# A change to a kernel

A Trainium2 kernel in Tile for eight cores. Each change is traced through the code before it is run; then its result is given, and at the end why.

## The inputs

From the reference program:

~~~python
kernel_name = 'mk_xattn_seq_d2_seqx_r8_cdd753'
~~~

The reference program's inputs, by name, type and shape, before any split over the cores:

~~~text
x: bfloat16 [8, 128, 256]
ctx_2048: bfloat16 [8, 128, 256]
L0_xattn_ln1_w: bfloat16 [256]
L0_xattn_ln1_b: bfloat16 [256]
L0_xattn_ln2_w: bfloat16 [256]
L0_xattn_ln2_b: bfloat16 [256]
L0_xattn_maa_x: bfloat16 [256]
L0_xattn_maa_w1: bfloat16 [256, 160]
L0_xattn_maa_w2: bfloat16 [5, 32, 256]
L0_xattn_maa_stack: bfloat16 [5, 256]
L0_xattn_time_decay: bfloat16 [256]
L0_xattn_decay_w1: bfloat16 [256, 64]
L0_xattn_decay_w2: bfloat16 [64, 256]
L0_xattn_faaaa: bfloat16 [32, 8]
L0_xattn_Wr: bfloat16 [256, 256]
L0_xattn_Wk: bfloat16 [256, 256]
L0_xattn_Wv: bfloat16 [256, 256]
L0_xattn_Wg: bfloat16 [256, 256]
L0_xattn_Wo: bfloat16 [256, 256]
L0_xattn_gn_w: bfloat16 [256]
L0_xattn_gn_b: bfloat16 [256]
L0_xattn_ffn_maa_k: bfloat16 [256]
L0_xattn_ffn_maa_r: bfloat16 [256]
L0_xattn_ffn_Wk: bfloat16 [256, 256]
L0_xattn_ffn_Wr: bfloat16 [256, 256]
L0_xattn_ffn_Wv: bfloat16 [256, 256]
L1_xattn_Wqkv0: bfloat16 [3072, 128]
L1_xattn_Wqkv1: bfloat16 [3072, 128]
L1_xattn_Winj0: bfloat16 [3072, 128]
L1_xattn_Winj1: bfloat16 [3072, 128]
L1_xattn_Wo: bfloat16 [128, 1024]
L1_xattn_bo: bfloat16 [128]
L1_xattn_r_w_bias: bfloat16 [16, 64]
~~~

## The kernel

This version passes the check below.

~~~python
from concourse import mybir
import concourse.bass as bass
from concourse.masks import make_identity
AF = mybir.ActivationFunctionType
ALU = mybir.AluOpType
AX = mybir.AxisListType
BF = mybir.dt.bfloat16
FH = mybir.dt.float16
F32 = mybir.dt.float32
ET = mybir.EngineType
def input_shard_spec():
    c = ("core_a", "core_b", "hbm")
    return {"x": (c, None, None), "ctx_2048": (c, None, None)}
def kernel(tc, ins, outs):
    with tc.sbuf_pool(name="sb", bufs=1) as sb, tc.psum_pool(name="ps", bufs=1) as ps:
        with tc.manual_schedule(engines={ET.PE, ET.Activation, ET.DVE, ET.Pool, ET.SP}):
            _body(tc, ins, outs, sb, ps)
def _body(tc, ins, outs, sb, ps):
    nc = tc.nc
    ins = {k: v[tuple(slice(None) for _ in v.shape)] for k, v in ins.items()}
    P0 = "L0_xattn_"
    P1 = "L1_xattn_"
    V, A, G, PE, SP = nc.vector, nc.scalar, nc.gpsimd, nc.tensor, nc.sync
    def T(shape, dt, name):
        return sb.tile(shape, dt, name=name)
    def bank(i, name, shape=None, dt=F32):
        shape = shape or (128, 512)
        return ps.tile(list(shape), dt, name=name, tag=f"b{i}")
    def mm(o, l, r, start=False, stop=False):
        PE.matmul(o, l, r, start=start, stop=stop, skip_group_check=True)
    def mms(lst, start=True, stop=True):
        n = len(lst)
        for i, (o, l, r) in enumerate(lst):
            mm(o, l, r, start and i == 0, stop and i == n - 1)
    def v2(ap):
        return ap.rearrange("p (a t) -> p a t", a=2)
    xin = ins["x"][0]
    ctx = ins["ctx_2048"][0]
    def load_vec(eng, name, src, n, dt=BF):
        t = T([128, n], dt, name)
        with nc.allow_non_contiguous_dma(reason="small vector"):
            eng.dma_start(out=t[:], in_=src.rearrange("(a p) -> p a", p=128))
        return t
    def load_T(name, src):
        r, c = src.shape
        t = T([128, c // 128, r], BF, name)
        SP.dma_start_transpose(t[:], src)
        return t
    dmy = T([128, 512], BF, "dmy")
    V.memset(dmy[:], 0.0)
    def fill(t, n, cols=512):
        for _ in range(n):
            mm(t[:, 0:cols], dmy[:, 0:128], dmy[:, 0:cols], True, True)
    A.preload_act_table(AF.Abs_reciprocal_sqrt)
    idf = T([128, 128], F32, "idf")
    make_identity(nc, idf[:])
    x = T([128, 256], BF, "x")
    SP.dma_start(out=x[:], in_=xin)
    mw1 = T([128, 2, 160], BF, "mw1")
    A.dma_start(out=mw1[:], in_=ins[P0 + "maa_w1"].rearrange("(a p) c -> p a c", p=128))
    ln1w = load_vec(SP, "ln1w", ins[P0 + "ln1_w"], 2)
    ln1b = load_vec(A, "ln1b", ins[P0 + "ln1_b"], 2)
    mxf = load_vec(G, "mxf", ins[P0 + "maa_x"], 2, F32)
    prev = T([128, 2, 2], BF, "prev")
    with nc.allow_non_contiguous_dma(reason="small vector"):
        SP.dma_start(out=prev[:], in_=ctx[0:2].rearrange("r (a p) -> p r a", p=128))
    w2f = T([128, 256], BF, "w2f")
    G.dma_start(out=w2f[:], in_=ins[P0 + "maa_w2"][0:4].flatten_outer_dims())
    eps = T([128, 1], F32, "eps")
    V.memset(eps[:], 1e-5)
    xB = T([128, 128], FH, "xB")
    V.memset(xB[:], 0.0)
    V.memset(xB[32:33, :], 1.0)
    hsel = T([128, 16], BF, "hsel")
    with nc.allow_low_precision(reason="exact 0/1"):
        V.tensor_reduce(hsel[:], idf[:].rearrange("p (h d) -> p h d", d=8), AX.X, ALU.add)
    blk = T([128, 128], BF, "blk")
    V.tensor_copy(blk[:].rearrange("p (h d) -> p h d", d=8), hsel[:, :, None].to_broadcast([128, 16, 8]))
    idb = T([128, 128], BF, "idb")
    V.tensor_copy(idb[:], idf[:])
    Cm = T([128, 128], BF, "Cm")
    ob = T([128, 128], BF, "ob")
    idh = T([128, 128], FH, "idh")
    V.tensor_copy(idh[:], idf[:])
    w2B = T([128, 5, 256], BF, "w2B")
    V.memset(w2B[:], 0.0)
    msk = T([128, 4], F32, "msk")
    V.tensor_reduce(msk[:], idf[:].rearrange("p (f c) -> p f c", f=4), AX.X, ALU.add)
    R = T([128, 1032], BF, "R")
    A.activation(R[:, 0:1024].rearrange("p (d m) -> p d m", d=8), blk[:, None, :].to_broadcast([128, 8, 128]), AF.Copy, scale=-0.125)
    sel = T([128, 8, 128], BF, "sel")
    A.activation(sel[:].rearrange("p d (h k) -> p d h k", k=8),
                 idb[:].rearrange("p (h d) -> p d h", d=8)[:, :, :, None].to_broadcast([128, 8, 16, 8]), AF.Copy)
    dw1 = T([128, 2, 128], BF, "dw1")
    dw2 = T([128, 256], BF, "dw2")
    Cx = T([128, 2, 257], BF, "Cx")
    V.memset(ob[:], 0.0078125)
    wext = [T([128, 4, 128], F32, f"wext{i}") for i in range(2)]
    for i in range(2):
        V.memset(wext[i][:, :, 0:1], 0.0)
    WvT = load_T("WvT", ins[P0 + "Wv"])
    WkT = load_T("WkT", ins[P0 + "Wk"])
    WrT = load_T("WrT", ins[P0 + "Wr"])
    WgT = load_T("WgT", ins[P0 + "Wg"])
    G.dma_start(out=w2B[0:32, 4, :], in_=ins[P0 + "maa_w2"][4])
    G.dma_start(out=w2B[32:33, :, :], in_=ins[P0 + "maa_stack"].rearrange("(o f) e -> o f e", o=1))
    with nc.allow_non_contiguous_dma(reason="small rows"):
        G.dma_start(out=dw1[:, :, 0:64], in_=ins[P0 + "decay_w1"].rearrange("(a p) c -> p a c", p=128))
    G.dma_start(out=dw2[0:64, :], in_=ins[P0 + "decay_w2"])
    tdec = load_vec(G, "tdec", ins[P0 + "time_decay"], 2)
    s0 = T([128, 2, 8], BF, "s0")
    with nc.allow_non_contiguous_dma(reason="state"):
        G.dma_start(out=s0[:], in_=ctx[2:10, :].flatten().rearrange("(T p d) -> p T d", p=128, d=8))
    uvec = load_vec(G, "uvec", ins[P0 + "faaaa"].flatten(), 2, F32)
    W1o = T([128, 1024], BF, "W1o")
    G.dma_start(out=W1o[:], in_=ins[P1 + "Wo"])
    ln2w = load_vec(G, "ln2w", ins[P0 + "ln2_w"], 2)
    ln2b = load_vec(G, "ln2b", ins[P0 + "ln2_b"], 2)
    gnw = load_vec(G, "gnw", ins[P0 + "gn_w"], 2, F32)
    gnb = load_vec(G, "gnb", ins[P0 + "gn_b"], 2, F32)
    u = T([128, 256], BF, "u")
    G.dma_start(out=u[:], in_=ctx)
    fmk = load_vec(G, "fmk", ins[P0 + "ffn_maa_k"], 2)
    def load_n(name, src):
        t = T([128, 2, 256], BF, name)
        SP.dma_start(out=t[:], in_=src.rearrange("(c p) e -> p c e", p=128))
        return t
    Won = load_n("Won", ins[P0 + "Wo"])
    Frn = load_n("Frn", ins[P0 + "ffn_Wr"])
    Fvn = load_n("Fvn", ins[P0 + "ffn_Wv"])
    FkT = load_T("FkT", ins[P0 + "ffn_Wk"])
    Wi = [load_T(f"Wi{c}", ins[P1 + f"Winj{c}"]) for c in range(2)]
    Wq = [load_T("Wq0", ins[P1 + "Wqkv0"]), T([128, 1, 3072], BF, "Wq1")]
    for lo, hi in ((0, 2048), (2048, 3072)):
        SP.dma_start_transpose(Wq[1][:, :, lo:hi], ins[P1 + "Wqkv1"][lo:hi])
    pt = bank(0, "pt")
    fill(pt, 8)
    st = T([128, 6], F32, "st")
    mv = T([128, 2], F32, "mv")
    rs = T([128, 1], F32, "rs")
    V.tensor_scalar(R[:].rearrange("p (d r) -> p d r", r=129)[:, :, 0:128].rearrange("p d (h e) -> p d h e", e=8)[:, :, :, 0],
                    hsel[:, None, :].to_broadcast([128, 8, 16]), 0.875, None, ALU.mult)
    V.bn_stats(st[:], x[:])
    V.bn_aggr(mv[:], st[:])
    A.activation(rs[:], mv[:, 1:2], AF.Abs_reciprocal_sqrt, bias=eps[:])
    bc = T([128, 128], BF, "bc")
    V.scalar_tensor_tensor(bc[:], blk[:], -0.125, idb[:], ALU.mult, ALU.add)
    xh = T([128, 256], FH, "xh")
    V.tensor_scalar(xh[:], x[:], mv[:, 0:1], rs[:], ALU.subtract, ALU.mult)
    V.memset(dw1[:, :, 64:128], 0.0)
    V.memset(dw2[64:128, :], 0.0)
    xe = T([128, 2, 130], FH, "xe")
    V.tensor_copy(xe[:, :, 1], prev[:, 1, :])
    mB = T([128, 2, 160], FH, "mB")
    A.preload_act_table(AF.Exp)
    for e in range(2):
        A.activation(mB[:, e, :], mw1[:, e, :], AF.Copy, scale=mxf[:, e:e + 1])
    nm = T([128, 1], F32, "nm")
    A.activation(nm[:], mv[:, 0:1], AF.Copy, scale=-1.0)
    xc = T([128, 256], FH, "xc")
    A.activation(xc[:], x[:], AF.Identity, bias=nm[:])
    mms([(pt[:, e * 128:(e + 1) * 128], xh[:, e * 128:(e + 1) * 128], idh[:]) for e in range(2)])
    for e in range(2):
        V.tensor_scalar(xe[:, e, 2:130], pt[:, e * 128:(e + 1) * 128], ln1w[:, e:e + 1], ln1b[:, e:e + 1], ALU.mult, ALU.add)
    cur = [xe[:, e, 2:130] for e in range(2)]
    sx = T([128, 2, 128], FH, "sx")
    V.tensor_tensor(sx[:], xe[:, :, 1:129], xe[:, :, 2:130], ALU.subtract)
    pl = bank(1, "pl")
    fill(pl, 3, 256)
    ln = [(pl[0:(128, 32)[o], o * 128:(o + 1) * 128], w_[:, e, o * 128:min(160, o * 128 + 128)], s_[e])
          for w_, s_ in ((mw1, cur), (mB, [sx[:, 0, :], sx[:, 1, :]])) for o in range(2) for e in range(2)]
    mms(ln)
    xA = T([128, 128], FH, "xA")
    A.activation(xA[:], pl[:, 0:128], AF.Tanh)
    A.activation(xB[0:32, :], pl[0:32, 128:256], AF.Tanh)
    w2A = T([128, 4, 256], BF, "w2A")
    for f in (1, 2, 0, 3):
        V.tensor_scalar(w2A[:, f, :], w2f[:], msk[:, f:f + 1], None, ALU.mult)
    V.tensor_scalar(Cm[:], idf[:], -0.0078125, None, ALU.add)
    V.memset(Cx[:].rearrange("p a b -> p (a b)")[:, 128:385], -0.001953125)
    V.memset(Cx[:, :, 256:257], 0.001953125)
    for c in range(2):
        V.tensor_scalar(Cx[:, c, c * 128:(c + 1) * 128], idf[:], 0.5, -0.001953125, ALU.mult, ALU.add)
    pw = bank(0, "pw")
    mms([(pw[:, 0:128], dw1[:, e, :], cur[e]) for e in range(2)], stop=False)
    def feat(pf, WT, src, start, stop):
        mms([(pf[:, o * 128:(o + 1) * 128], WT[:, e, o * 128:(o + 1) * 128], src[e]) for o in range(2) for e in range(2)], start, stop)
    xm = {}
    def pm_mm(f, b):
        pm = bank(b, f"pm{f}")
        l = []
        for e in range(2):
            o = pm[:, e * 128:(e + 1) * 128]
            if f < 4:
                l.append((o, w2A[:, f, e * 128:(e + 1) * 128], xA[:]))
            l.append((o, w2B[:, f, e * 128:(e + 1) * 128], xB[:]))
        mms(l)
        return pm
    def xm_tt(f, pm):
        t = T([128, 2, 128], FH, f"xm{f}")
        V.tensor_tensor(t[:], v2(pm[:, 0:256]), sx[:], ALU.mult)
        xm[f] = [t[:, e, :] for e in range(2)]
    pvT = bank(5, "pvT")
    feat(pvT, WvT, cur, True, False)
    pm1 = pm_mm(1, 2)
    pm2 = pm_mm(2, 3)
    pm0 = pm_mm(0, 4)
    pkT = bank(6, "pkT")
    feat(pkT, WkT, cur, True, False)
    xm_tt(1, pm1)
    xm_tt(2, pm2)
    xm_tt(0, pm0)
    mms([(pw[:, 0:128], dw1[:, e, :], xm[1][e]) for e in range(2)], start=False)
    dwT = T([128, 128], FH, "dwT")
    A.activation(dwT[:], pw[:, 0:128], AF.Tanh)
    pm3 = pm_mm(3, 2)
    xm_tt(3, pm3)
    ae = [T([128, 8, 128], BF, f"ae{i}") for i in range(2)]
    for i in range(2):
        V.tensor_copy(ae[i][:, :, 0], s0[:, i, :])
    feat(pvT, WvT, xm[2], False, True)
    vT = T([128, 2, 128], FH, "vT")
    A.copy(vT[:], v2(pvT[:, 0:256]))
    blkU = T([128, 2, 128], BF, "blkU")
    for i in range(2):
        A.activation(blkU[:, i, :], blk[:], AF.Copy, scale=uvec[:, i:i + 1])
    pm4 = pm_mm(4, 4)
    xm_tt(4, pm4)
    feat(pkT, WkT, xm[0], False, True)
    kT = T([128, 2, 128], FH, "kT")
    V.tensor_copy(kT[:], v2(pkT[:, 0:256]))
    pw2 = bank(1, "pw2")
    mms([(pw2[:, i * 128:(i + 1) * 128], dw2[:, i * 128:(i + 1) * 128], dwT[:]) for i in range(2)])
    e1 = T([128, 2, 128], F32, "e1")
    A.activation(e1[:, 0, :], pw2[:, 0:128], AF.Exp, bias=tdec[:, 0:1])
    def vexp(c, b):
        Ti, dh = c // 2, c % 2
        pv = bank(b, f"pv{c}")
        mms([(pv[:, d * 128:(d + 1) * 128], sel[:, dh * 4 + d, :], vT[:, Ti, :]) for d in range(4)])
        return pv
    pv0 = vexp(0, 0)
    A.activation(wext[0][:, :, 1:128], e1[:, 0:1, 0:127].to_broadcast([128, 4, 127]), AF.Exp, scale=-1.0)
    pv1 = vexp(1, 3)
    prT = bank(7, "prT")
    feat(prT, WrT, cur, True, False)
    feat(prT, WrT, xm[3], False, True)
    V.tensor_tensor(ae[0][:, 0:4, 1:128], pv0[:].rearrange("p (d t) -> p d t", d=4)[:, :, 0:127],
                    kT[:, 0:1, 0:127].to_broadcast([128, 4, 127]), ALU.mult)
    ve = {}
    def ve_copy(c, pv):
        ve[c] = T([128, 4, 128], BF, f"ve{c}")
        A.copy(ve[c][:], pv[:].rearrange("p (d t) -> p d t", d=4))
    def ae_tt(eng, c):
        Ti, dh = c // 2, c % 2
        eng.tensor_tensor(ae[Ti][:, dh * 4:dh * 4 + 4, 1:128], ve[c][:, :, 0:127],
                          kT[:, Ti:Ti + 1, 0:127].to_broadcast([128, 4, 127]), ALU.mult)
    ve_copy(1, pv1)
    pv2 = vexp(2, 5)
    pv3 = vexp(3, 0)
    rT = T([128, 2, 128], BF, "rT")
    A.copy(rT[:], v2(prT[:, 0:256]))
    ve_copy(2, pv2)
    A.activation(e1[:, 1, :], pw2[:, 128:256], AF.Exp, bias=tdec[:, 1:2])
    A.activation(wext[1][:, :, 1:128], e1[:, 1:2, 0:127].to_broadcast([128, 4, 127]), AF.Exp, scale=-1.0)
    S = {}
    pr = {}
    def scan(c):
        Ti, dh = c // 2, c % 2
        S[c] = T([128, 4, 128], BF, f"S{c}")
        V.tensor_tensor_scan(S[c][:].rearrange("p a b -> p (a b)"), wext[Ti][:].rearrange("p a b -> p (a b)"),
                             ae[Ti][:, dh * 4:dh * 4 + 4, :].rearrange("p a b -> p (a b)"), 0.0, ALU.mult, ALU.add)
    def prod(c):
        pr[c] = T([128, 4, 128], BF, f"pr{c}")
        V.tensor_tensor(pr[c][:], S[c][:], rT[:, c // 2:c // 2 + 1, :].to_broadcast([128, 4, 128]), ALU.mult)
    patt = [bank(6 + i, f"patt{i}") for i in range(2)]
    def red(c):
        Ti, dh = c // 2, c % 2
        for d in range(4):
            o = (dh * 4 + d) * 128
            mm(patt[Ti][:, 0:128], R[:, o:o + 128], pr[c][:, d, :], start=(dh == 0 and d == 0), stop=(c == 3 and d == 3))
    ae_tt(G, 1)
    ae_tt(G, 2)
    scan(0)
    prod(0)
    pg = bank(2, "pg")
    feat(pg, WgT, cur, True, False)
    feat(pg, WgT, xm[4], False, True)
    ve_copy(3, pv3)
    rk = T([128, 2, 128], BF, "rk")
    G.tensor_tensor(rk[:], rT[:], kT[:], ALU.mult)
    ae_tt(G, 3)
    th = T([128, 256], F32, "th")
    A.activation(th[:], pg[:, 0:256], AF.Tanh, scale=0.5)
    A.preload_act_table(AF.Abs_reciprocal_sqrt)
    scan(1)
    scan(2)
    prod(1)
    prod(2)
    pn = [bank((1, 5)[i], f"pn{i}") for i in range(2)]
    pwo = [bank((0, 3)[e], f"pwo{e}") for e in range(2)]
    fill(pn[0], 3)
    for e in range(2):
        mms([(pwo[e][:, 0:257], Won[:, c, e * 128:(e + 1) * 128], Cx[:, c, :]) for c in range(2)])
    def wT(pt_, Wn):
        mms([(pt_[:, (e * 2 + c) * 128:(e * 2 + c + 1) * 128], Wn[:, c, e * 128:(e + 1) * 128], idb[:]) for c in range(2) for e in range(2)])
    red(0)
    pc = bank(5, "pc")
    mms([(pc[:, i * 128:(i + 1) * 128], blkU[:, i, :], rk[:, i, :]) for i in range(2)])
    cx = T([128, 2, 128], FH, "cx")
    A.copy(cx[:], v2(pc[:, 0:256]))
    cv = T([128, 2, 128], BF, "cv")
    fmr = load_vec(G, "fmr", ins[P0 + "ffn_maa_r"], 2)
    G.tensor_tensor(cv[:], cx[:], vT[:], ALU.mult)
    fk1 = T([128, 2, 256], BF, "fk1")
    G.tensor_tensor(fk1[:], FkT[:], fmk[:, :, None].to_broadcast([128, 2, 256]), ALU.mult)
    xe2 = T([128, 2, 130], FH, "xe2")
    G.tensor_tensor(xe2[:, :, 1], prev[:, 0, :], ln2b[:], ALU.subtract)
    l2f = T([128, 2], F32, "l2f")
    G.tensor_copy(l2f[:], ln2w[:])
    rwf = load_vec(G, "rwf", ins[P1 + "r_w_bias"].flatten(), 8, F32)
    bof = load_vec(G, "bof", ins[P1 + "bo"], 1, F32)
    fill(pn[0], 2)
    red(1)
    red(2)
    mm(patt[0][:, 0:128], bc[:], cv[:, 0, :], stop=True)
    mm(patt[1][:, 0:128], bc[:], cv[:, 1, :])
    WoW = [T([128, 2, 257], FH, f"WoW{i}") for i in range(2)]
    def wow(i, e):
        A.activation(WoW[i][:, e, :], pwo[e][:, 0:257], AF.Copy, scale=(gnw, gnb)[i][:, e:e + 1])
    sq = T([128, 2, 128], BF, "sq")
    rg = T([128, 2, 128], F32, "rg")
    pgn = T([128, 2, 128], F32, "pgn")
    agT = T([128, 2, 128], FH, "agT")
    g2T = T([128, 2, 128], FH, "g2T")
    def proj_c(i, e, t):
        for o in range(2):
            mm(pxc[:, o * 128:(o + 1) * 128], WoW[i][:, e, o * 128:(o + 1) * 128], t, stop=(i == 0 and e == 1 and o == 1))
    def proj_x(i, e, t):
        mm(px1[:, 0:256], t, WoW[i][:, e, 0:256])
        mm(px1[:, 0:256], t, WoW[i][:, e, 256:257].to_broadcast([128, 256]), stop=(i == 0 and e == 1))
    scan(3)
    prod(3)
    wow(1, 0)
    wow(1, 1)
    wow(0, 0)
    wow(0, 1)
    A.activation(sq[:, 0, :], patt[0][:, 0:128], AF.Square)
    mm(pn[0][:, 0:128], blk[:], sq[:, 0, :], True, True)
    A.activation(rg[:, 0, :], pn[0][:, 0:128], AF.Abs_reciprocal_sqrt, bias=eps[:], scale=0.125)
    red(3)
    px1 = bank(1, "px1")
    pxc = bank(4, "pxc")
    V.scalar_tensor_tensor(g2T[:].rearrange("p a b -> p (a b)"), th[:], 1.0, pg[:, 0:256], ALU.add, ALU.mult)
    V.tensor_tensor(pgn[:, 0, :], patt[0][:, 0:128], g2T[:, 0, :], ALU.mult)
    A.activation(sq[:, 1, :], patt[1][:, 0:128], AF.Square)
    mms([(pxc[:, o * 128:(o + 1) * 128], xc[:, o * 128:(o + 1) * 128], idh[:]) for o in range(2)], stop=False)
    proj_c(1, 0, g2T[:, 0, :])
    mm(pn[1][:, 0:128], blk[:], sq[:, 1, :], True, True)
    A.activation(rg[:, 1, :], pn[1][:, 0:128], AF.Abs_reciprocal_sqrt, bias=eps[:], scale=0.125)
    V.tensor_tensor(agT[:, 0, :], pgn[:, 0, :], rg[:, 0, :], ALU.mult)
    V.tensor_tensor(pgn[:, 1, :], patt[1][:, 0:128], g2T[:, 1, :], ALU.mult)
    proj_c(1, 1, g2T[:, 1, :])
    pFr = bank(0, "pFr")
    wT(pFr, Frn)
    proj_c(0, 0, agT[:, 0, :])
    mm(px1[:, 0:256], idb[:], x[:], start=True)
    proj_x(1, 0, g2T[:, 0, :])
    V.tensor_tensor(agT[:, 1, :], pgn[:, 1, :], rg[:, 1, :], ALU.mult)
    FrT = T([128, 2, 256], BF, "FrT")
    A.copy(FrT[:].rearrange("p a b -> p (a b)"), pFr[:])
    fr1 = T([128, 2, 256], BF, "fr1")
    G.tensor_tensor(fr1[:], FrT[:], fmr[:, :, None].to_broadcast([128, 2, 256]), ALU.mult)
    WoC = T([128, 8, 128], FH, "WoC")
    pwc = {0: bank(6, "pwc0")}
    def woc(i):
        for n in range(4):
            o = (i * 4 + n) * 128
            mm(pwc[i][:, n * 128:(n + 1) * 128], W1o[:, o:o + 128], Cm[:], n == 0, n == 3)
    proj_c(0, 1, agT[:, 1, :])
    woc(0)
    V.tensor_copy(WoC[:, 0:4, :], pwc[0][:].rearrange("p (n o) -> p n o", n=4))
    pFv = bank(3, "pFv")
    FvT = T([128, 2, 256], BF, "FvT")
    wT(pFv, Fvn)
    mxs = []
    for p in range(2):
        m = T([128, 2, 128], BF, f"mx{p}")
        G.memset(m[:], 0.0)
        mxs.append(m)
    v1 = T([128, 2, 16, 65], FH, "v1")
    G.memset(v1[:, :, :, 64:65], 1.0)
    hot = T([128, 128], BF, "hot")
    G.memset(hot[:], 0.0)
    G.memset(hot[0:1, :], 1.0)
    G.memset(hot[64:65, :], 1.0)
    def uc(c):
        return u[:, c * 128:(c + 1) * 128]
    pj = {}
    def qk_u(p, b=6):
        pj[p] = bank(b, f"pq{p}")
        l = []
        for w in range(2 if p < 4 else 1):
            o0 = w * 1024 + p * 128
            l += [(pj[p][:, w * 256 + c * 128:w * 256 + (c + 1) * 128], Wi[c][:, 0, o0:o0 + 128], uc(c)) for c in range(2)]
        mms(l, stop=False)
    sqx = T([128, 2, 128], BF, "sqx")
    pxw = T([128, 2, 128], FH, "pxw")
    rs2 = T([128, 128], F32, "rs2")
    kU = T([128, 4, 256], F32, "kU")
    pku = {}
    def ku_mm(i, b):
        pku[i] = bank(b, f"pku{i}")
        mms([(pku[i][:, n * 256 + c * 128:n * 256 + (c + 1) * 128], Wi[c][:, 0, 1024 + (4 + 2 * i + n) * 128:1024 + (5 + 2 * i + n) * 128], uc(c))
             for n in range(2) for c in range(2)])
    def ku_evac(i):
        A.copy(kU[:, 2 * i:2 * i + 2, :].rearrange("p a b -> p (a b)"), pku[i][:])
    A.activation(sqx[:], v2(pxc[:, 0:256]), AF.Square)
    for e in range(2):
        A.activation(pxw[:, e, :], pxc[:, e * 128:(e + 1) * 128], AF.Copy, scale=l2f[:, e:e + 1])
    pvar = bank(2, "pvar")
    mms([(pvar[:, 0:128], ob[:], sqx[:, e, :]) for e in range(2)])
    pk = bank(0, "pk")
    prr = bank(5, "prr")
    mms([(pk[:, o * 128:(o + 1) * 128], FkT[:, e, o * 128:(o + 1) * 128], ln2b[:, e:e + 1].to_broadcast([128, 128])) for e in range(2) for o in range(2)], stop=False)
    mms([(prr[:, 0:256], ln2b[:, e:e + 1].to_broadcast([128, 128]), FrT[:, e, :]) for e in range(2)], stop=False)
    A.activation(rs2[:], pvar[:, 0:128], AF.Abs_reciprocal_sqrt, bias=eps[:], scale=0.5)
    pwc[1] = bank(6, "pwc1")
    woc(1)
    ku_mm(0, 7)
    A.copy(FvT[:].rearrange("p a b -> p (a b)"), pFv[:])
    A.preload_act_table(AF.Exp)
    V.tensor_tensor(xe2[:, :, 2:130], pxw[:], rs2[:, None, :].to_broadcast([128, 2, 128]), ALU.mult)
    cur2 = [xe2[:, e, 2:130] for e in range(2)]
    sx2 = T([128, 2, 128], FH, "sx2")
    V.tensor_tensor(sx2[:], xe2[:, :, 1:129], xe2[:, :, 2:130], ALU.subtract)
    V.tensor_copy(WoC[:, 4:8, :], pwc[1][:].rearrange("p (n o) -> p n o", n=4))
    mms([(pk[:, o * 128:(o + 1) * 128], FkT[:, e, o * 128:(o + 1) * 128], cur2[e]) for e in range(2) for o in range(2)], False, False)
    mms([(prr[:, 0:256], cur2[e], FrT[:, e, :]) for e in range(2)], False, False)
    mms([(pk[:, o * 128:(o + 1) * 128], fk1[:, e, o * 128:(o + 1) * 128], sx2[:, e, :]) for e in range(2) for o in range(2)], False, True)
    mms([(prr[:, 0:256], sx2[:, e, :], fr1[:, e, :]) for e in range(2)], False, True)
    kk = T([128, 2, 128], FH, "kk")
    r1 = T([128, 2, 128], FH, "r1")
    V.tensor_scalar(r1[:], v2(pk[:, 0:256]), 0.0, None, ALU.max)
    V.tensor_tensor(kk[:], r1[:], r1[:], ALU.mult)
    thr = T([128, 256], F32, "thr")
    ku_evac(0)
    A.activation(thr[:], prr[:, 0:256], AF.Tanh, scale=0.5)
    proj_x(1, 1, g2T[:, 1, :])
    for e in range(2):
        proj_x(0, e, agT[:, e, :])
    pkv = bank(4, "pkv")
    mms([(pkv[:, 0:256], kk[:, e, :], FvT[:, e, :]) for e in range(2)])
    ku_mm(1, 2)
    ku_evac(1)
    pq0 = [bank(6, "pq0"), bank(7, "pk0")]
    for w in range(2):
        mms([(pq0[w][:, c * 128:(c + 1) * 128], Wi[c][:, 0, w * 1024:w * 1024 + 128], uc(c)) for c in range(2)], stop=False)
    pvv = {}
    def v_u(hf, c, b):
        pvv[hf, c] = bank(b, f"pvv{hf}{c}")
        o0 = 2048 + hf * 512
        mm(pvv[hf, c][:], uc(c), Wi[c][:, 0, o0:o0 + 512], start=True)
    v_u(0, 0, 3)
    v_u(0, 1, 5)
    qk_u(1, 2)
    tmp = T([128, 256], F32, "tmp")
    V.scalar_tensor_tensor(tmp[:], thr[:], 1.0, pkv[:, 0:256], ALU.add, ALU.mult)
    z = T([128, 256], FH, "z")
    V.scalar_tensor_tensor(z[:], tmp[:], 0.5, px1[:, 0:256], ALU.mult, ALU.add)
    zb = T([128, 256], FH, "zb")
    G.tensor_scalar(zb[:], z[:], bof[:], None, ALU.add)
    every = T([128, 8, 256], BF, "every")
    mine = T([128, 256], BF, "mine")
    def zc(c):
        return z[:, c * 128:(c + 1) * 128]
    qT, kT1 = {}, {}
    attn = T([128, 8, 2, 128], FH, "attn")
    attT = T([128, 8, 256], FH, "attT")
    def qk_z(p):
        l = []
        for w in range(2):
            o0 = w * 1024 + p * 128
            l += [(pj[p][:, w * 256 + c * 128:w * 256 + (c + 1) * 128], Wq[c][:, 0, o0:o0 + 128], zc(c)) for c in range(2)]
        mms(l, start=False)
    def q_evac(p):
        qT[p] = T([128, 256], FH, f"q{p}")
        A.activation(qT[p][:], pj[p][:, 0:256], AF.Identity, bias=rwf[:, p:p + 1])
    def k_evac(p):
        kT1[p] = T([128, 256], FH, f"k{p}")
        if p < 4:
            (A.copy if p == 2 else V.tensor_copy)(kT1[p][:], pj[p][:, 256:512])
        else:
            V.tensor_tensor(kT1[p][:], pj[p][:, 256:512], kU[:, p - 4, :], ALU.add)
    def v_z(hf, c):
        o0 = 2048 + hf * 512
        mm(pvv[hf, c][:], zc(c), Wq[c][:, 0, o0:o0 + 512], stop=True)
    def v_evac(hf, c):
        A.copy(v1[:, c, hf * 8:(hf + 1) * 8, 0:64], pvv[hf, c][:].rearrange("p (h d) -> p h d", d=64))
    s1b, s2b, po, mT, Pt, pmx, ptt = {}, {}, {}, {}, {}, {}, {}
    def s1(p):
        s1b[p] = [bank((4, 7)[par] if p in (1, 3) else par, f"s1_{p}_{par}") for par in range(2)]
        for it in range(2):
            for par in range(2):
                r0 = par * 64
                mm(s1b[p][par][:, it * 256:(it + 1) * 256], qT[p][r0:r0 + 64, it * 128:(it + 1) * 128], kT1[p][r0:r0 + 64, :], it == 0, it == 1)
    def max_half(p, par):
        with nc.allow_low_precision(reason="max rounded to bf16"):
            V.tensor_reduce(mxs[p % 2][:, :, 64 * par], s1b[p][par][:].rearrange("p (i j) -> p i j", i=2), AX.X, ALU.max, negate=True)
    def maxes(p):
        for par in range(2):
            max_half(p, par)
    def tm(p):
        pmx[p] = bank(6 if p == 7 else 2, f"pmx{p}", (128, 2, 128), BF)
        for it in range(2):
            PE.transpose(pmx[p][:, it, :], mxs[p % 2][:, it, :], idb[:])
    def tm_evac(eng, p):
        mT[p] = T([128, 2, 128], BF, f"mT{p}")
        (A.copy if eng is A else V.tensor_copy)(mT[p][:], pmx[p][:])
    def s2_main(p):
        s2b[p] = [bank(par if p == 7 else (3, 5)[par], f"s2_{p}_{par}") for par in range(2)]
        for jt in range(2):
            for par in range(2):
                r0 = par * 64
                mm(s2b[p][par][:, jt * 256:(jt + 1) * 256], kT1[p][r0:r0 + 64, jt * 128:(jt + 1) * 128], qT[p][r0:r0 + 64, :], jt == 0)
    def s2_half(p, par):
        r0 = par * 64
        t = s2b[p][par]
        for jt in range(2):
            mm(t[:, jt * 256:(jt + 1) * 256], kT1[p][r0:r0 + 64, jt * 128:(jt + 1) * 128], qT[p][r0:r0 + 64, :], jt == 0)
        s2_shift(p, (par,))
    def s2_shift(p, pars=(0, 1)):
        for par in pars:
            r0 = par * 64
            mm(v2(s2b[p][par][:]), hot[r0:r0 + 64, :],
               mT[p][r0:r0 + 64].rearrange("p a b -> p (a b)")[:, None, :].to_broadcast([64, 2, 256]), stop=True)
    def s2(p):
        s2_main(p)
        s2_shift(p)
    def exps(p):
        for par in range(2):
            exp_half(p, par)
    def exp_half(p, par):
        Pt[2 * p + par] = T([128, 2, 256], BF, f"P{2 * p + par}")
        A.activation(Pt[2 * p + par][:], v2(s2b[p][par][:]), AF.Exp, scale=0.125)
    def pv(p):
        po[p] = bank(2 if p == 6 else 4, f"po{p}")
        n = 0
        for par in range(2):
            h = 2 * p + par
            for it in range(2):
                o = (it * 2 + par) * 65
                for jt in range(2):
                    mm(po[p][:, o:o + 65], Pt[h][:, jt, it * 128:(it + 1) * 128], v1[:, jt, h, :], n == 0, n == 7)
                    n += 1
    rcs = {}
    def recip(p):
        rcs[p] = T([128, 4], F32, f"rc{p}")
        V.reciprocal(rcs[p][:], po[p][:, 0:260].rearrange("p (g d) -> p g d", d=65)[:, :, 64])
    def norm(p):
        ov = po[p][:, 0:260].rearrange("p (g d) -> p g d", d=65)
        rc = rcs[p]
        V.tensor_tensor(attn[:, p].rearrange("p i (h d) -> p (i h) d", d=64), ov[:, :, 0:64], rc[:, :, None].to_broadcast([128, 4, 64]), ALU.mult)
    def pv_half(p, par):
        t = po[p, par] = bank((3, 5)[par], f"po{p}_{par}")
        for it in range(2):
            for jt in range(2):
                mm(t[:, it * 65:it * 65 + 65], Pt[2 * p + par][:, jt, it * 128:(it + 1) * 128], v1[:, jt, 2 * p + par, :], it + jt == 0, it + jt == 2)
    def recip_half(p, par):
        rcs[p, par] = T([128, 2], F32, f"rc{p}_{par}")
        V.reciprocal(rcs[p, par][:], po[p, par][:, 0:130].rearrange("p (g d) -> p g d", d=65)[:, :, 64])
    def norm_half(p, par):
        ov = po[p, par][:, 0:130].rearrange("p (g d) -> p g d", d=65)
        rc = rcs[p, par]
        V.tensor_tensor(attn[:, p, :, par * 64:par * 64 + 64], ov[:, :, 0:64], rc[:, :, None].to_broadcast([128, 2, 64]), ALU.mult)
    def ptr(p):
        ptt[p] = bank({5: 4, 7: 0}.get(p, 7), f"ptr{p}", (128, 2, 128), FH)
        for it in range(2):
            PE.transpose(ptt[p][:, it, :], attn[:, p, it, :], idh[:])
    def ptr_evac(p):
        (V.tensor_copy if p >= 3 else A.copy)(v2(attT[:, p, :]), ptt[p][:])
    def collective_ctx():
        return tc.collective(replica_groups=[list(range(8))], shared_outs=[every[:]], sems=4)
    with collective_ctx() as cc:
        recv = cc.sems
        for w in range(2):
            mms([(pq0[w][:, c * 128:(c + 1) * 128], Wq[c][:, 0, w * 1024:w * 1024 + 128], zc(c)) for c in range(2)], start=False)
        qk_z(1)
        qT[0] = T([128, 256], FH, "q0")
        A.activation(qT[0][:], pq0[0][:, 0:256], AF.Identity, bias=rwf[:, 0:1])
        kT1[0] = T([128, 256], FH, "k0")
        V.tensor_copy(kT1[0][:], pq0[1][:, 0:256])
        def py_mm(n):
            mm(py[:, 0:256], WoC[:, n, :], attT[:, n, :], stop=(n == 7))
        q_evac(1)
        k_evac(1)
        v_z(0, 0)
        v_evac(0, 0)
        s1(0)
        maxes(0)
        v_z(0, 1)
        v_evac(0, 1)
        qk_u(2)
        qk_z(2)
        q_evac(2)
        k_evac(2)
        s1(1)
        maxes(1)
        s2_main(0)
        tm(0)
        tm_evac(A, 0)
        s1(2)
        max_half(2, 0)
        qk_u(3)
        qk_z(3)
        q_evac(3)
        s2_shift(0)
        exps(0)
        k_evac(3)
        max_half(2, 1)
        tm(1)
        tm_evac(A, 1)
        s1(3)
        maxes(3)
        qk_u(4)
        qk_z(4)
        s2(1)
        q_evac(4)
        k_evac(4)
        exps(1)
        for s in range(2, 7):
            if 5 <= s + 2 < 8:
                q_evac(s + 2)
            if s >= 4:
                ptr_evac(s - 4)
            if s == 3:
                v_evac(1, 1)
            if s > 2:
                s2(s - 1)
            tm(s)
            if 2 < s < 6:
                exps(s - 1)
            if s == 6:
                exp_half(5, 0)
            tm_evac(A, s)
            if s == 6:
                exp_half(5, 1)
            pv(s - 2)
            recip(s - 2)
            if s == 2:
                v_u(1, 0, 7)
                v_z(1, 0)
                v_evac(1, 0)
            if s + 3 < 8:
                qk_u(s + 3)
                qk_z(s + 3)
                k_evac(s + 3)
            if s >= 3:
                ptr(s - 3)
            norm(s - 2)
            if s + 2 < 8:
                s1(s + 2)
                maxes(s + 2)
            if s == 2:
                v_u(1, 1, 7)
                v_z(1, 1)
        tm(7)
        s2b[6] = [bank((3, 5)[par], f"s2_6_{par}") for par in range(2)]
        s2_half(6, 0)
        tm_evac(V, 7)
        s2_main(7)
        s2_half(6, 1)
        s2_shift(7)
        ptr_evac(3)
        exps(6)
        exps(7)
        A.preload_act_table(AF.Abs_reciprocal_sqrt)
        pv(5)
        recip(5)
        norm(5)
        ptr(4)
        ptr_evac(4)
        py = bank(6, "py")
        mm(py[:, 0:256], Cm[:], zb[:], start=True)
        for n in range(3):
            py_mm(n)
        pv(6)
        recip(6)
        ptr(5)
        norm(6)
        ptr_evac(5)
        pv_half(7, 0)
        recip_half(7, 0)
        py_mm(3)
        py_mm(4)
        norm_half(7, 0)
        ptr(6)
        pv_half(7, 1)
        recip_half(7, 1)
        ptr_evac(6)
        norm_half(7, 1)
        py_mm(5)
        pvr = [bank(2 + i, f"pvr{i}") for i in range(2)]
        fill(pvr[0], 1)
        ptr(7)
        ptr_evac(7)
        py_mm(6)
        fill(pvr[0], 1)
        py_mm(7)
        fill(pvr[0], 1, 256)
        sq3 = T([128, 256], BF, "sq3")
        rs3 = T([128, 256], F32, "rs3")
        hs = [slice(0, 128), slice(128, 256)]
        for i, h in enumerate(hs):
            A.activation(sq3[:, h], py[:, h], AF.Square)
            mm(pvr[i][:, 0:128], ob[:], sq3[:, h], True, True)
        for i, h in enumerate(hs):
            A.activation(rs3[:, h], pvr[i][:, 0:128], AF.Abs_reciprocal_sqrt, bias=eps[:])
            V.tensor_tensor(mine[:, h], py[:, h], rs3[:, h], ALU.mult)
        for h in range(4):
            r = slice(h * 32, h * 32 + 32)
            cc.remote_dma_broadcast_einops(every[r], mine[r], remote_sem=recv[h], repeat="R p f -> S p R f")
        for h in range(4):
            cc.wait_inc(recv[h], 16, acquire=[every[h * 32:h * 32 + 32]])
    for h in range(4):
        r = slice(h * 32, h * 32 + 32)
        SP.dma_start(out=outs[0][:, r, :].rearrange("b p l -> p b l"), in_=every[r])
~~~

## The check

Each version is built for the chip and then run in the instruction-level simulator with its race detector on. The run must end, and the outputs must be finite and agree with the reference within bounds. A version can fail by a data race, a semaphore race, a deadlock, NaN or inf, wrong values, a read of memory that it has not written, or a refusal by the build. The simulator fills memory that was never written with NaN and refuses most reads of bytes that still belong to an earlier tile. Tile gives a tile its slot at its first write; tiles of one tag take their slots in the order in which the code first writes them, while other ready work may be reordered; a deadlock over slots is found when the kernel is built.

## Change 1, to the kernel above

~~~diff
--- before.py
+++ after.py
@@ -51,7 +51,7 @@
     def fill(t, n, cols=512):
         for _ in range(n):
             mm(t[:, 0:cols], dmy[:, 0:128], dmy[:, 0:cols], True, True)
-    A.preload_act_table(AF.Abs_reciprocal_sqrt)
+    A.preload_act_table(AF.Exp)
     idf = T([128, 128], F32, "idf")
     make_identity(nc, idf[:])
     x = T([128, 256], BF, "x")
@@ -68,6 +68,9 @@
     G.dma_start(out=w2f[:], in_=ins[P0 + "maa_w2"][0:4].flatten_outer_dims())
     eps = T([128, 1], F32, "eps")
     V.memset(eps[:], 1e-5)
+    cst = T([128, 2], F32, "cst")
+    V.memset(cst[:, 0:1], -0.0078125)
+    V.memset(cst[:, 1:2], -0.001953125)
     xB = T([128, 128], FH, "xB")
     V.memset(xB[:], 0.0)
     V.memset(xB[32:33, :], 1.0)
@@ -91,10 +94,14 @@
     sel = T([128, 8, 128], BF, "sel")
     A.activation(sel[:].rearrange("p d (h k) -> p d h k", k=8),
                  idb[:].rearrange("p (h d) -> p d h", d=8)[:, :, :, None].to_broadcast([128, 8, 16, 8]), AF.Copy)
+    Cx = T([128, 2, 257], BF, "Cx")
+    for c in range(2):
+        A.activation(Cx[:, c, c * 128:(c + 1) * 128], idf[:], AF.Identity, bias=cst[:, 1:2], scale=0.5)
+        A.activation(Cx[:, c, (1 - c) * 128:(2 - c) * 128], idf[:], AF.Identity, bias=cst[:, 1:2], scale=0.0)
     dw1 = T([128, 2, 128], BF, "dw1")
     dw2 = T([128, 256], BF, "dw2")
-    Cx = T([128, 2, 257], BF, "Cx")
     V.memset(ob[:], 0.0078125)
+    V.memset(Cx[:, :, 256:257], 0.001953125)
     wext = [T([128, 4, 128], F32, f"wext{i}") for i in range(2)]
     for i in range(2):
         V.memset(wext[i][:, :, 0:1], 0.0)
@@ -104,6 +111,30 @@
     WgT = load_T("WgT", ins[P0 + "Wg"])
     G.dma_start(out=w2B[0:32, 4, :], in_=ins[P0 + "maa_w2"][4])
     G.dma_start(out=w2B[32:33, :, :], in_=ins[P0 + "maa_stack"].rearrange("(o f) e -> o f e", o=1))
+    u = T([128, 256], BF, "u")
+    def load_n(name, src):
+        t = T([128, 2, 256], BF, name)
+        SP.dma_start(out=t[:], in_=src.rearrange("(c p) e -> p c e", p=128))
+        return t
+    Won = load_n("Won", ins[P0 + "Wo"])
+    Frn = load_n("Frn", ins[P0 + "ffn_Wr"])
+    Fvn = load_n("Fvn", ins[P0 + "ffn_Wv"])
+    SP.dma_start(out=u[:], in_=ctx)
+    FkT = load_T("FkT", ins[P0 + "ffn_Wk"])
+    Wi = [load_T(f"Wi{c}", ins[P1 + f"Winj{c}"]) for c in range(2)]
+    Wq = [load_T("Wq0", ins[P1 + "Wqkv0"]), T([128, 1, 3072], BF, "Wq1")]
+    for lo, hi in ((0, 2048), (2048, 3072)):
+        SP.dma_start_transpose(Wq[1][:, :, lo:hi], ins[P1 + "Wqkv1"][lo:hi])
+    pt = [bank((0, 2)[e], f"pt{e}") for e in range(2)]
+    fill(pt[0], 8)
+    st = T([128, 6], F32, "st")
+    mv = T([128, 2], F32, "mv")
+    rs = T([128, 1], F32, "rs")
+    V.tensor_scalar(R[:].rearrange("p (d r) -> p d r", r=129)[:, :, 0:128].rearrange("p d (h e) -> p d h e", e=8)[:, :, :, 0],
+                    hsel[:, None, :].to_broadcast([128, 8, 16]), 0.875, None, ALU.mult)
+    V.bn_stats(st[:], x[:])
+    V.bn_aggr(mv[:], st[:])
+    G.tensor_scalar(rs[:], mv[:, 1:2], 1e-5, -0.5, ALU.add, ALU.pow)
     with nc.allow_non_contiguous_dma(reason="small rows"):
         G.dma_start(out=dw1[:, :, 0:64], in_=ins[P0 + "decay_w1"].rearrange("(a p) c -> p a c", p=128))
     G.dma_start(out=dw2[0:64, :], in_=ins[P0 + "decay_w2"])
@@ -118,31 +149,7 @@
     ln2b = load_vec(G, "ln2b", ins[P0 + "ln2_b"], 2)
     gnw = load_vec(G, "gnw", ins[P0 + "gn_w"], 2, F32)
     gnb = load_vec(G, "gnb", ins[P0 + "gn_b"], 2, F32)
-    u = T([128, 256], BF, "u")
-    G.dma_start(out=u[:], in_=ctx)
     fmk = load_vec(G, "fmk", ins[P0 + "ffn_maa_k"], 2)
-    def load_n(name, src):
-        t = T([128, 2, 256], BF, name)
-        SP.dma_start(out=t[:], in_=src.rearrange("(c p) e -> p c e", p=128))
-        return t
-    Won = load_n("Won", ins[P0 + "Wo"])
-    Frn = load_n("Frn", ins[P0 + "ffn_Wr"])
-    Fvn = load_n("Fvn", ins[P0 + "ffn_Wv"])
-    FkT = load_T("FkT", ins[P0 + "ffn_Wk"])
-    Wi = [load_T(f"Wi{c}", ins[P1 + f"Winj{c}"]) for c in range(2)]
-    Wq = [load_T("Wq0", ins[P1 + "Wqkv0"]), T([128, 1, 3072], BF, "Wq1")]
-    for lo, hi in ((0, 2048), (2048, 3072)):
-        SP.dma_start_transpose(Wq[1][:, :, lo:hi], ins[P1 + "Wqkv1"][lo:hi])
-    pt = bank(0, "pt")
-    fill(pt, 8)
-    st = T([128, 6], F32, "st")
-    mv = T([128, 2], F32, "mv")
-    rs = T([128, 1], F32, "rs")
-    V.tensor_scalar(R[:].rearrange("p (d r) -> p d r", r=129)[:, :, 0:128].rearrange("p d (h e) -> p d h e", e=8)[:, :, :, 0],
-                    hsel[:, None, :].to_broadcast([128, 8, 16]), 0.875, None, ALU.mult)
-    V.bn_stats(st[:], x[:])
-    V.bn_aggr(mv[:], st[:])
-    A.activation(rs[:], mv[:, 1:2], AF.Abs_reciprocal_sqrt, bias=eps[:])
     bc = T([128, 128], BF, "bc")
     V.scalar_tensor_tensor(bc[:], blk[:], -0.125, idb[:], ALU.mult, ALU.add)
     xh = T([128, 256], FH, "xh")
@@ -152,16 +159,20 @@
     xe = T([128, 2, 130], FH, "xe")
     V.tensor_copy(xe[:, :, 1], prev[:, 1, :])
     mB = T([128, 2, 160], FH, "mB")
-    A.preload_act_table(AF.Exp)
+    l1f = T([128, 2, 2], F32, "l1f")
+    V.tensor_copy(l1f[:, 0, :], ln1w[:])
+    V.tensor_copy(l1f[:, 1, :], ln1b[:])
+    A.activation(Cm[:], idf[:], AF.Identity, bias=cst[:, 0:1])
+    A.activation(mB[:, 0, :], mw1[:, 0, :], AF.Copy, scale=mxf[:, 0:1])
     for e in range(2):
-        A.activation(mB[:, e, :], mw1[:, e, :], AF.Copy, scale=mxf[:, e:e + 1])
+        mm(pt[e][:, 0:128], xh[:, e * 128:(e + 1) * 128], idh[:], True, True)
+    V.tensor_scalar(xe[:, 0, 2:130], pt[0][:, 0:128], ln1w[:, 0:1], ln1b[:, 0:1], ALU.mult, ALU.add)
+    A.activation(xe[:, 1, 2:130], pt[1][:, 0:128], AF.Identity, bias=l1f[:, 1, 1:2], scale=l1f[:, 0, 1:2])
+    A.activation(mB[:, 1, :], mw1[:, 1, :], AF.Copy, scale=mxf[:, 1:2])
     nm = T([128, 1], F32, "nm")
     A.activation(nm[:], mv[:, 0:1], AF.Copy, scale=-1.0)
     xc = T([128, 256], FH, "xc")
     A.activation(xc[:], x[:], AF.Identity, bias=nm[:])
-    mms([(pt[:, e * 128:(e + 1) * 128], xh[:, e * 128:(e + 1) * 128], idh[:]) for e in range(2)])
-    for e in range(2):
-        V.tensor_scalar(xe[:, e, 2:130], pt[:, e * 128:(e + 1) * 128], ln1w[:, e:e + 1], ln1b[:, e:e + 1], ALU.mult, ALU.add)
     cur = [xe[:, e, 2:130] for e in range(2)]
     sx = T([128, 2, 128], FH, "sx")
     V.tensor_tensor(sx[:], xe[:, :, 1:129], xe[:, :, 2:130], ALU.subtract)
@@ -176,11 +187,6 @@
     w2A = T([128, 4, 256], BF, "w2A")
     for f in (1, 2, 0, 3):
         V.tensor_scalar(w2A[:, f, :], w2f[:], msk[:, f:f + 1], None, ALU.mult)
-    V.tensor_scalar(Cm[:], idf[:], -0.0078125, None, ALU.add)
-    V.memset(Cx[:].rearrange("p a b -> p (a b)")[:, 128:385], -0.001953125)
-    V.memset(Cx[:, :, 256:257], 0.001953125)
-    for c in range(2):
-        V.tensor_scalar(Cx[:, c, c * 128:(c + 1) * 128], idf[:], 0.5, -0.001953125, ALU.mult, ALU.add)
     pw = bank(0, "pw")
     mms([(pw[:, 0:128], dw1[:, e, :], cur[e]) for e in range(2)], stop=False)
     def feat(pf, WT, src, start, stop):
@@ -577,7 +583,7 @@
         for it in range(2):
             PE.transpose(ptt[p][:, it, :], attn[:, p, it, :], idh[:])
     def ptr_evac(p):
-        (V.tensor_copy if p >= 3 else A.copy)(v2(attT[:, p, :]), ptt[p][:])
+        (V.tensor_copy if p >= 3 and p != 5 else A.copy)(v2(attT[:, p, :]), ptt[p][:])
     def collective_ctx():
         return tc.collective(replica_groups=[list(range(8))], shared_outs=[every[:]], sems=4)
     with collective_ctx() as cc:
@@ -673,32 +679,33 @@
         ptr_evac(3)
         exps(6)
         exps(7)
-        A.preload_act_table(AF.Abs_reciprocal_sqrt)
         pv(5)
         recip(5)
         norm(5)
         ptr(4)
         ptr_evac(4)
+        pv(6)
+        recip(6)
         py = bank(6, "py")
         mm(py[:, 0:256], Cm[:], zb[:], start=True)
-        for n in range(3):
+        for n in range(2):
             py_mm(n)
-        pv(6)
-        recip(6)
         ptr(5)
+        ptr_evac(5)
+        A.preload_act_table(AF.Abs_reciprocal_sqrt)
         norm(6)
-        ptr_evac(5)
         pv_half(7, 0)
         recip_half(7, 0)
+        py_mm(2)
+        pv_half(7, 1)
+        norm_half(7, 0)
+        recip_half(7, 1)
+        ptr(6)
         py_mm(3)
         py_mm(4)
-        norm_half(7, 0)
-        ptr(6)
-        pv_half(7, 1)
-        recip_half(7, 1)
+        py_mm(5)
+        norm_half(7, 1)
         ptr_evac(6)
-        norm_half(7, 1)
-        py_mm(5)
         pvr = [bank(2 + i, f"pvr{i}") for i in range(2)]
         fill(pvr[0], 1)
         ptr(7)
~~~

### Trace

1. Hunks in order.
- First table preload becomes `AF.Exp`.
- New `cst` [128,2] F32 with two memsets.
- `Cx` is built by four ACT activations, plus a DVE memset of column 256.
- `u`, `load_n`, the weight loads and the layer-norm statistics move ahead of the Pool loads. `u` goes from Pool to SP. `pt` becomes two tiles on tags b0 and b2. `rs` is now a Pool `tensor_scalar` with add and pow.
- The old copies of those lines are removed.
- New `l1f` [128,2,2] F32. `Cm` moves to ACT, the two transposes go to two banks, and `xe[:, 1]` is written by ACT.
- The old DVE builds of `Cm` and `Cx` are removed.
- `ptr_evac(5)` moves to ACT.
- The tail is reordered: tags b2 to b7 and b0, `py`, and the last table preload.

2. Is every byte of `Cx` written, with the same values? For c=0 the first activation writes columns 0:128 as 0.5·idf − 0.001953125, and the second writes (1−0)·128 = 128 to 256 as 0·idf − 0.001953125. For c=1 the diagonal block is 128:256 and the constant block is 0:128. `V.memset(Cx[:, :, 256:257], 0.001953125)` fills the last column of both.
The old code filled flat 128:385, which is c=0 columns 128 to 256 and c=1 columns 0 to 127, then wrote column 256 and the diagonal blocks. The contents match. `idf` is a finite identity, so scale 0.0 creates no NaN. Both columns of `cst` are memset before `Cx` is built.

3. Does `Cm` keep its value? `A.activation(Cm[:], idf[:], AF.Identity, bias=cst[:, 0:1])` gives idf − 0.0078125 with scale 1, as before. Its first readers are `woc(0)` and the `py` seed, both far later. Closed.

4. Can SP load `u`? Casting during a DMA is limited to the Pool queue, the Trainium skill's DMA page states. `ctx` is also the source of `prev`, a BF tile loaded by `SP.dma_start` in the passing version. So `ctx` is already bf16 and `u` (BF) needs no cast. `Won`, `Frn` and `Fvn` were on SP already. The transposes all remain on SP, so no second transposing stream appears.

5. Is `rs` right, and can its place on the Pool queue lock up? It computes (var + 1e-5)^(−0.5), the value that Abs_reciprocal_sqrt with `eps` gave. Operands are SBUF F32 [128,1], which Pool may touch. Whether Pool takes pow is not stated by the Trainium skill, so a small doubt stays about the build.
For a lock: Pool reaches `rs` after the `w2f` and `w2B` loads, and waits for `bn_aggr` on DVE. DVE before `bn_aggr` needs `idf`, `x`, and ACT's fill of `R` (for the strided write of `R`). ACT's `R`, `sel` and `Cx` need `blk`, `idb`, `idf` and `cst`, all made earlier. The DVE memset of `Cx` column 256 could at worst wait for ACT's `Cx` writes, whose inputs are earlier DVE and Pool work. None of them needs a Pool load placed after `rs`. The Pool loads of `dw1`, `dw2` and `tdec` follow and depend on no later DVE work, except that the memsets of `dw1` and `dw2` come afterwards and touch other columns or rows. No cycle.

6. Two `pt` banks. `fill(pt[0], 8)` writes b0. Then `mm(pt[e][:, 0:128], ..., True, True)` starts and closes each bank by itself, so accumulation flags clear per bank. DVE reads `pt[0]` on b0 and ACT reads `pt[1]` on b2: different banks, hence no collision. The next b0 tile is `pw` and the next b2 tile is `pm1`. Both first writes come after the respective readers in the code, and no printed line between them makes those readers wait on `pw` or `pm1`. `pt` is not indexed as a single tile anywhere later; `wT` uses its own `pt_`.

7. Does ACT apply the right layer-norm column? `l1f[:, 0, :]` holds `ln1w` and `l1f[:, 1, :]` holds `ln1b`; the activation has scale `l1f[:, 0, 1:2]` and bias `l1f[:, 1, 1:2]`, so weight and bias of e=1. The copies are issued on DVE before the activation, and F32 suits a pointer scalar. `sx` reads columns 1 to 129 of both halves: column 1 from `prev`, columns 2:130 from DVE (e=0) and ACT (e=1), all tracked. `mB[:, 1]` comes later on ACT but before `ln` in the code.

8. Table sets. With Exp loaded first, the early ACT work is Copy, Identity, Tanh and Exp. The Trainium skill's ScalarE page puts tanh with exp and the cheap functions in every set. `Abs_reciprocal_sqrt` is preloaded after `th`, as before. In the tail the preload moves behind `ptr_evac(5)`, with `exps(7)` ahead of it and `sq3`/`rs3` after. Nothing uses exp afterwards.

9. Tail slots, by tag.
- b2: `pmx6` (evacuated by ACT in trip s=6), then `po6`, then `pvr0`. `recip(6)` and `norm(6)` precede `fill(pvr[0], 1)`.
- b4: `po4`, `po5` (read by `norm(5)`), then `ptr5`, whose transposes follow `norm(5)`.
- b6: `pmx7`, evacuated by `tm_evac(V, 7)`, then `py`.
- b7: `ptr3` read by `ptr_evac(3)`, `ptr4` read by `ptr_evac(4)`, then `ptr6`.
- b3: `s2_6_0`, `po7_0`, `pvr1`. `exps(6)` releases the first, `norm_half(7, 0)` the second.
- b5: `s2_6_1`, then `po7_1`.
- b0: `s2_7_0`, read by `exps(7)`, then `ptr7`.
Every reader stands before the next tile's first write.

10. Does any tail read run ahead of its producer? `py_mm(0)` and `py_mm(1)` read `attT` 0 and 1, evacuated in trips s=4 and 5; `py_mm(2)` needs trip s=6. `py_mm(3)` and `py_mm(4)` follow `ptr_evac(3)` and `ptr_evac(4)`. `py_mm(5)` follows `ptr_evac(5)`, now on ACT, emitted straight after `ptr(5)`. `ptr(6)` follows `norm(6)`. `norm_half(7, 0)` follows `recip_half(7, 0)`, and `norm_half(7, 1)` follows `recip_half(7, 1)`. `ptr(7)` follows both halves. `py_mm(6)` follows `ptr_evac(6)`; `py_mm(7)` closes the group. The order n = 0,1,2,...,7 is unchanged, with one start on the seed.

11. Could the new order across engines lock? PE at `py_mm(5)` needs ACT's copy of `ptr5`. ACT's copy waits for `exps(7)`, whose scores PE issued earlier. PE at `ptr(6)` needs `norm(6)` on DVE, behind `recip(6)`, which needs only `pv(6)`. No wait points forward.

12. Weighing. No missing writer, slot inversion, bank clash or cycle was found. The riskiest new access is ACT's read of `pt[1]` beside DVE's read of `pt[0]`, closed by `bank((0, 2)[e], f"pt{e}")`. The remaining doubt is pow on Pool at the build. The forecast is a pass.

Verdict before the run: it passes the check (chance of passing: 87 in 100).

### Result

The version was refused by the build.

~~~text
AssertionError: tensor_scalar on nc.gpsimd: op0=add and op1=pow must each be one of bypass, add, subtract, mult, max, min, is_equal, is_gt, is_ge, is_le, is_lt, the Pool engine's TENSOR_SCALAR op set (neuron-cc: NCC_IXCG966 "Instruction engine check failed (Pool)"; a bit-vector op pair is a Vector-engine-only form there, NCC_IBIR766). not_equal and the bit-vector ops run on nc.vector.tensor_scalar; divide, pow, mod and abs_max on neither engine's tensor_scalar
~~~

## Trying a fix

The message refuses a `tensor_scalar` on `nc.gpsimd` with op0=add and op1=pow. Only `G.tensor_scalar(rs[:], mv[:, 1:2], 1e-5, -0.5, ALU.add, ALU.pow)` matches: add is in the listed set, pow is not. Step 5 left this as a doubt. Moving the line to DVE would fail too, since the message rules pow out on both engines. The other new Pool work has no pow, and `zb` uses add alone. A repair has to supply (var + 1e-5)^(-0.5) for `xh`. The ACT function with bias `eps` does that, as in the passing version. It is not in the Exp preload's stated company, so the first preload must name its set, and Exp must be preloaded straight after `rs`.

~~~diff
--- before.py
+++ after.py
@@ -52,5 +52,5 @@
         for _ in range(n):
             mm(t[:, 0:cols], dmy[:, 0:128], dmy[:, 0:cols], True, True)
-    A.preload_act_table(AF.Exp)
+    A.preload_act_table(AF.Abs_reciprocal_sqrt)
     idf = T([128, 128], F32, "idf")
     make_identity(nc, idf[:])
@@ -135,5 +135,6 @@
     V.bn_stats(st[:], x[:])
     V.bn_aggr(mv[:], st[:])
-    G.tensor_scalar(rs[:], mv[:, 1:2], 1e-5, -0.5, ALU.add, ALU.pow)
+    A.activation(rs[:], mv[:, 1:2], AF.Abs_reciprocal_sqrt, bias=eps[:])
+    A.preload_act_table(AF.Exp)
     with nc.allow_non_contiguous_dma(reason="small rows"):
         G.dma_start(out=dw1[:, :, 0:64], in_=ins[P0 + "decay_w1"].rearrange("(a p) c -> p a c", p=128))
~~~

No pow is left, and `rs` is computed as in the passing version. ACT reaches it after `R`, `sel` and `Cx`, whose inputs are earlier DVE and Pool work, so waiting for `bn_aggr` closes no cycle. `Cx` uses Identity, a filler function of every set, before the Exp preload. No tile or bank is added. The build stopped early, so a second fault in the two `pt` banks or the reordered tail could still show; the recount finds none. Chance of passing: 90 in 100.

The patched version passed the check.

The run confirms that the build takes the ACT form of `rs` and that the rest of change 1 passes with it; the patched version was not run on a chip. The patch cures the fault. It gives up Exp as the first table and puts `rs` back on ACT, behind the `Cx` activations in program order. Neither preload edit was tested alone. The try's claim that the preloads "must" be so goes too far: the build puts a table load before every activation that needs one, and the run does not show that either preload edit was needed. The try also speaks of other new Pool work, but the `rs` line was the only compute instruction that change 1 added on Pool; `zb` was there before.

## Why change 1 failed

The build admits on Pool's `tensor_scalar` only a fixed operator set, checked for each operator as the instruction is built; the message is the source of that rule. No shape, slot or order of events matters. Before the change, `A.activation(rs[:], mv[:, 1:2], AF.Abs_reciprocal_sqrt, bias=eps[:])` took the inverse root through a table function on ACT, so no ALU operator had to express it. The build refused the failing version, so no program of it exists to run.

The trace in hindsight. Step 5 reached the line and went wrong. It found the operands legal for Pool, left the operator as "a small doubt" and spent the rest of the step on a possible lock. Step 12 forecast a pass at 87 with that check open.

The printed code gave a warning. `ALU.pow` appears nowhere before the change, where the `tensor_scalar` lines use add, subtract, mult or max. A first use of an operator, on Pool, deserved far more weight, although the exact list appears only in the message.

The patched version keeps both `pt` banks and the reordered tail and passes, which bears out the forecast's reading of those parts.

To carry over. When a change moves arithmetic to `nc.gpsimd.tensor_scalar`, check each ALU operator against the Pool set as well as operand memory and dtype; `pow` is refused there, and by the message on the Vector engine's `tensor_scalar` too.
